# Attention operand staging: reversed part order for queries, dim-major head layout, merged stack loads, and max-row stores moved to the sync queue

A Trainium2 kernel in raw Bass, reviewed for correctness before it was run.

## The reference

~~~python
import numpy as np
import jax
import jax.numpy as jnp
def _softmax(x, axis=-1):
    return jax.nn.softmax(x, axis=axis)
def _gelu(x):
    return jax.nn.gelu(x, approximate=True)
def _silu(x):
    return jax.nn.silu(x)
def _sigmoid(x):
    return jax.nn.sigmoid(x)
def _layernorm(x, axis=-1, eps=1e-05):
    m = jnp.mean(x, axis=axis, keepdims=True)
    v = jnp.var(x, axis=axis, keepdims=True)
    return (x - m) / jnp.sqrt(v + eps)
def _scatter_add(tgt, idx, src, axis=0):
    return tgt.at[idx].add(src)
def _segment_sum(src, seg, n):
    return jax.ops.segment_sum(src, seg, n)
kernel_name = 'mk_recurrent_d1_jaxref_r4_1ab953'
def setup_inputs(seed: int=0):
    np.random.seed(seed)
    _w = jnp.asarray
    def _L0_attn_setup():
        import jax, jax.numpy as jnp
        import numpy as np
        D_MODEL = 256
        NUM_HEADS = 16
        HEAD_DIM = D_MODEL // NUM_HEADS
        SCALE = float(np.sqrt(HEAD_DIM))
        def _xavier(key, shape):
            fan_out, fan_in = shape
            lim = float(np.sqrt(6.0 / (fan_in + fan_out)))
            return jax.random.uniform(key, shape, jnp.float32, -lim, lim)
        key = jax.random.key(seed)
        kx, kqkv, ko = jax.random.split(key, 3)
        B, T = (2, 512)
        x = jax.random.normal(kx, (B, T, D_MODEL), jnp.float32)
        W_qkv = _xavier(kqkv, (3 * D_MODEL, D_MODEL))
        b_qkv = jnp.zeros((3 * D_MODEL,), jnp.float32)
        W_o = _xavier(ko, (D_MODEL, D_MODEL))
        b_o = jnp.zeros((D_MODEL,), jnp.float32)
        return {'x': x, 'W_qkv': W_qkv, 'b_qkv': b_qkv, 'W_o': W_o, 'b_o': b_o}
    _L0_attn_in = _L0_attn_setup()
    def _L0_ffn_setup():
        import jax, jax.numpy as jnp
        import numpy as np
        E = 16
        K = 4
        NG = 4
        TG = 2
        SCALE = 2.5
        NORM_TOPK = True
        H = 256
        I = 128
        SH_I = I * 2
        B, S = (2, 512)
        key = jax.random.key(seed)
        ks = jax.random.split(key, 9)
        def w(k, shape, fan_in):
            return jax.random.normal(k, shape, jnp.float32) * (1.0 / np.sqrt(fan_in))
        return {'hidden_states': jax.random.normal(ks[0], (B, S, H), jnp.float32), 'gate_w': w(ks[1], (E, H), H), 'gate_bias': jnp.zeros((E,), jnp.float32), 'Wg': w(ks[2], (E, I, H), H), 'Wu': w(ks[3], (E, I, H), H), 'Wd': w(ks[4], (E, H, I), I), 'Ws_g': w(ks[5], (SH_I, H), H), 'Ws_u': w(ks[6], (SH_I, H), H), 'Ws_d': w(ks[7], (H, SH_I), SH_I)}
    _L0_ffn_in = _L0_ffn_setup()
    _d = {'L0_attn_x': _L0_attn_in['x'], 'L0_attn_W_qkv': _L0_attn_in['W_qkv'], 'L0_attn_b_qkv': _L0_attn_in['b_qkv'], 'L0_attn_W_o': _L0_attn_in['W_o'], 'L0_attn_b_o': _L0_attn_in['b_o'], 'L0_ffn_gate_w': _L0_ffn_in['gate_w'], 'L0_ffn_gate_bias': _L0_ffn_in['gate_bias'], 'L0_ffn_Wg': _L0_ffn_in['Wg'], 'L0_ffn_Wu': _L0_ffn_in['Wu'], 'L0_ffn_Wd': _L0_ffn_in['Wd'], 'L0_ffn_Ws_g': _L0_ffn_in['Ws_g'], 'L0_ffn_Ws_u': _L0_ffn_in['Ws_u'], 'L0_ffn_Ws_d': _L0_ffn_in['Ws_d']}
    _x0 = _d['L0_attn_x']
    _d['L0_attn_x'] = jax.random.normal(jax.random.fold_in(jax.random.key(seed), 1), (4, 1024, 256), dtype=_x0.dtype)
    del _x0
    return _d
def reference(L0_attn_x, L0_attn_W_qkv, L0_attn_b_qkv, L0_attn_W_o, L0_attn_b_o, L0_ffn_gate_w, L0_ffn_gate_bias, L0_ffn_Wg, L0_ffn_Wu, L0_ffn_Wd, L0_ffn_Ws_g, L0_ffn_Ws_u, L0_ffn_Ws_d):
    def _L0_attn_ref(x, W_qkv, b_qkv, W_o, b_o):
        import jax, jax.numpy as jnp
        import numpy as np
        D_MODEL = 256
        NUM_HEADS = 16
        HEAD_DIM = D_MODEL // NUM_HEADS
        SCALE = float(np.sqrt(HEAD_DIM))
        def _xavier(key, shape):
            fan_out, fan_in = shape
            lim = float(np.sqrt(6.0 / (fan_in + fan_out)))
            return jax.random.uniform(key, shape, jnp.float32, -lim, lim)
        B, T, C = x.shape
        qkv = x @ W_qkv.T + b_qkv
        qkv = qkv.reshape(B, T, 3, NUM_HEADS, HEAD_DIM)
        qkv = jnp.transpose(qkv, (2, 0, 3, 1, 4))
        Q, K, V = (qkv[0], qkv[1], qkv[2])
        scores = jnp.einsum('bhqd,bhkd->bhqk', Q, K) / SCALE
        attn = jax.nn.softmax(scores, axis=-1)
        out = jnp.einsum('bhqk,bhkd->bhqd', attn, V)
        out = jnp.transpose(out, (0, 2, 1, 3)).reshape(B, T, C)
        return out @ W_o.T + b_o
    def _L0_ffn_ref(hidden_states, gate_w, gate_bias, Wg, Wu, Wd, Ws_g, Ws_u, Ws_d):
        import jax, jax.numpy as jnp
        import numpy as np
        E = 16
        K = 4
        NG = 4
        TG = 2
        SCALE = 2.5
        NORM_TOPK = True
        H = 256
        I = 128
        SH_I = I * 2
        B, S = (2, 512)
        x = hidden_states
        b, s, h = x.shape
        n = b * s
        xf = x.reshape(n, h)
        logits = xf @ gate_w.T
        scores = jax.nn.sigmoid(logits)
        sfc = scores + gate_bias
        epg = E // NG
        grp = sfc.reshape(n, NG, epg)
        g_scores = jax.lax.top_k(grp, 2)[0].sum(-1)
        _, gidx = jax.lax.top_k(g_scores, TG)
        gmask = jax.nn.one_hot(gidx, NG, dtype=sfc.dtype).sum(1)
        emask = jnp.repeat(gmask, epg, axis=1)
        masked = jnp.where(emask > 0, sfc, -jnp.inf)
        _, topk_idx = jax.lax.top_k(masked, K)
        topk_w = jnp.take_along_axis(scores, topk_idx, axis=1)
        if K > 1 and NORM_TOPK:
            topk_w = topk_w / (topk_w.sum(-1, keepdims=True) + 1e-20)
        topk_w = topk_w * SCALE
        cw = (jax.nn.one_hot(topk_idx, E, dtype=topk_w.dtype) * topk_w[..., None]).sum(1)
        hg = jnp.einsum('nh,eih->nei', xf, Wg)
        hu = jnp.einsum('nh,eih->nei', xf, Wu)
        act = jax.nn.silu(hg) * hu
        y = jnp.einsum('nei,ne,ehi->nh', act, cw, Wd)
        shared = jax.nn.silu(xf @ Ws_g.T) * (xf @ Ws_u.T) @ Ws_d.T
        y = y + shared
        return (x + y.reshape(b, s, h)).astype(hidden_states.dtype)
    x = L0_attn_x
    xn = _layernorm(x, axis=-1)
    s = _L0_attn_ref(xn, L0_attn_W_qkv, L0_attn_b_qkv, L0_attn_W_o, L0_attn_b_o)
    g = _silu(_L0_ffn_ref(xn, L0_ffn_gate_w, L0_ffn_gate_bias, L0_ffn_Wg, L0_ffn_Wu, L0_ffn_Wd, L0_ffn_Ws_g, L0_ffn_Ws_u, L0_ffn_Ws_d))
    x = x + s * g
    return x
_drawn_inputs = setup_inputs
def setup_inputs(seed=0):
    import zlib
    import numpy as np
    out = dict(_drawn_inputs(seed))
    spreads = {'L0_attn_b_qkv': (0.0, 0.1), 'L0_attn_b_o': (0.0, 0.1), 'L0_ffn_gate_bias': (0.0, 0.1)}
    factors = {}
    for name, (base, spread) in spreads.items():
        noise = np.random.default_rng([zlib.crc32(name.encode()), seed]).standard_normal(out[name].shape)
        drawn = base * np.exp(spread * noise) if base else spread * noise
        out[name] = jnp.asarray(drawn.astype(out[name].dtype))
    for name, factor in factors.items():
        out[name] = (out[name] * factor).astype(out[name].dtype)
    return out
~~~

## The kernel before

This version passed the check below.

Parts that the change does not touch are left out, as marked.

~~~python
from contextlib import ExitStack
import concourse.bass as bass
from concourse import mybir
F32 = mybir.dt.float32
F32R = mybir.dt.float32r
BF16 = mybir.dt.bfloat16
ALU = mybir.AluOpType
ACT = mybir.ActivationFunctionType
AX = mybir.AxisListType
P = 128
NB, T, D = 4, 1024, 256
HEADS, HD = 16, 16
N = NB * T
TILES = N // P
TB = T // P
KC = D // P
E, TOPK, NG, TG = 16, 4, 4, 2
EPG = E // NG
I = 128
NE = E + 2
CH = 512
CT = CH // P
CPB = T // CH
HPG = 4
GROUPS = NB * HEADS // HPG
GPB = HEADS // HPG
VW = HD + 1
KT = T // P
PARTS = 3
STACK = 6 * HD
ROWS = STACK + PARTS
EPS = 1e-5
ROUTE_SCALE = 2.5
PRODUCTS = [(0, 0), (1, 0), (2, 0), (0, 1), (1, 1), (0, 2)]
def ds(start, size):
    return bass.ds(start, size)
class Link:
    def __init__(self, eng, sem, start=0):
        self.eng, self.sem, self.start, self.n = eng, sem, start, 0
    def put(self, ins):
        ins.then_inc(self.sem, 1)
        self.n += 1
    def wait(self):
        self.eng.wait_ge(self.sem, self.start + self.n)
    def __call__(self, ins):
        self.put(ins)
        self.wait()
def project_and_ffn(nc, t, scr, xg, ident):
    with ExitStack() as ctx:
        sb = lambda name, shape, dt=F32: ctx.enter_context(nc.sbuf_tensor(name, shape, dt))
        sem = lambda name: ctx.enter_context(nc.semaphore(name))
        wqk32 = sb("wqk32", [P, KC, 2 * D])
        wqk = [sb(f"wqk{i}", [P, KC, 2 * D], F32R) for i in range(2)]
        wvg = sb("wvg_sb", [P, KC, D + E])
        bqk = sb("bqk_sb", [P, 4])
        bv = sb("bv_sb", [P, D])
        gbias = sb("gbias_sb", [P, E])
# ... lines 58 to 61 left out
        xT = [sb(f"xT{i}", [P, KC, N], F32R) for i in range(2)]
        qk32 = sb("qk32", [P, 2, CH])
        rest = sb("rest", [P, 2, CH])
        parts = sb("parts", [P, 2, PARTS, CH], BF16)
        vst = sb("vst", [P, GPB, KT, HPG, VW])
        logit = sb("logit", [P, TILES, E])
        score = sb("score", [P, TILES, E])
# ... lines 69 to 74 left out
        WG, WU, WD = 0, KC * I, 2 * KC * I
# ... lines 76 to 80 left out
        gu = ctx.enter_context(nc.psum_tensor("gu", [P, 4, 512], F32))
        yy = ctx.enter_context(nc.psum_tensor("yy", [P, 4, 512], F32))
        PASSES = [(0, 0), (1, 0), (0, 1)]
# ... lines 84 to 99 left out
        we_high = sem("we_high")
        we_ready = sem("we_ready")
        g_ready, u_ready = sem("g_ready"), sem("u_ready")
        silu_done, act_done = sem("silu_done"), sem("act_done")
        act_high, act_low = sem("act_high"), sem("act_low")
        y_ready, y_added = sem("y_ready"), sem("y_added")
        block = ctx.enter_context(nc.Block())
        CHUNKS = N // CH
        PAIRS = NE // 2
        PAIR_STEPS = 2 * CHUNKS
        STEPS = PAIRS * PAIR_STEPS
        SPLIT_AT = 2
        QK_AT = {4 * m + 1: m for m in range(4)}
        def v_bank(k):
            return (yy, gu)[k % 4 // 2][:, 2 + k % 2]
        def tile_of(c):
            return (c % NB * CPB + c // NB) * CT
        @block.sync
        def _(sp):
            xv = t["x"].rearrange("(t p) d -> p t d", p=P)
            sp.dma_start(xg[:, 0:TB, :], xv[:, 0:TB, :]).then_inc(x_first, 16)
            sp.dma_start(wvg[:], t["wvg"]).then_inc(w_in, 16)
            sp.dma_start(bqk[:], t["bqk"]).then_inc(w_in, 16)
            sp.dma_start(bv[:], t["bv"].to_broadcast([P, D])).then_inc(w_in, 16)
            sp.dma_start(gbias[:], t["gbias"].to_broadcast([P, E])).then_inc(w_in, 16)
            for b in range(1, NB):
                if b > 1:
                    sp.wait_ge(x_rest, 16 * (b - 1))
                sp.dma_start(xg[:, b * TB:(b + 1) * TB, :], xv[:, b * TB:(b + 1) * TB, :]).then_inc(x_rest, 16)
                if b == 1:
                    sp.dma_start(wqk32[:], t["wqk"]).then_inc(w_in, 16)
                    for i in range(2):
                        sp.dma_start(we32[:, i], t["we"][i]).then_inc(we_in[i], 16)
            sp.sem_inc(v_stored, 16)
            for s in parts_stored:
                sp.sem_inc(s, 32)
            with sp.Fori(0, NB) as b:
                sp.wait_ge(v_copied, TB * b + TB + 4)
                sp.dma_start(scr["v"][ds(b * GPB, GPB)].rearrange("g p n -> p g n"),
                             vst[:].rearrange("p g k j w -> p g (k j w)")).then_inc(v_stored, 16)
            def load_expert(pair, i):
                sp.wait_ge(we_ready, 2 * pair + i + 1)
                sp.dma_start(we32[:, i], t["we"][ds(2 * pair + i, 1)].rearrange("a p n -> p (a n)"))\
                    .then_inc(we_in[i], 16)
            def store_parts(pair, m):
                sp.wait_ge(split_done, 4 * (pair - 1) + m + 1)
                for i in range(2):
                    sp.dma_start(
                        scr["qk"][ds(GPB * (pair - 1) + (m % 2) * 2 + i, 1), m // 2].rearrange(
                            "a s r t -> r (a s) t"),
                        parts[64 * i:64 * i + 64, m % 2],
                    ).then_inc(parts_stored[m % 2], 16)
            load_expert(1, 0)
            load_expert(1, 1)
            with sp.Fori(1, PAIRS - 1) as pair:
                load_expert(pair + 1, 0)
                store_parts(pair, 0)
# ... lines 157 to 162 left out
            for s in parts_stored:
                sp.wait_ge(s, 32 + 2 * 32 * CHUNKS)
        @block.gpsimd
        def _(pool):
            nc.gpsimd.memset(ident[:], 0.0).then_inc(ident_zero, 1)
            pool.wait_ge(ident_zero, 1)
            nc.gpsimd.affine_select(out=ident[:], in_=ident[:], compare_op=ALU.not_equal, fill=1.0, base=0,
                                    pattern=[[-1, P]], channel_multiplier=1).then_inc(ident_ready, 1)
            pool.sem_inc(xT_ready, 2)
            with pool.Fori(0, NB) as b:
                for half in range(CPB):
                    pool.wait_ge(xT_high, 2 * b + half + 1)
                    cols = ds((half * NB + b) * CH, CH)
                    nc.gpsimd.tensor_tensor(xT[1][:, :, cols], xTb[:, :, half * CH:(half + 1) * CH],
                                            xT[0][:, :, cols].bitcast(F32), ALU.subtract).then_inc(xT_ready, 1)
            def ffn_pair(pair, first=False):
                for q in range(PAIR_STEPS):
                    n = pair * PAIR_STEPS + q
                    if not (first and q == 0):
                        pool.wait_ge(act_high, n)
                        h = (q - 1) % 2
                        nc.gpsimd.tensor_tensor(act[1][:, h], act32[:, h], act[0][:, h].bitcast(F32),
                                                ALU.subtract).then_inc(act_low, 1)
                    if not first and q - 1 in QK_AT:
                        m = QK_AT[q - 1]
                        pool.wait_ge(qk_copied, 4 * (pair - 1) + m + 1 + 2)
                        nc.gpsimd.tensor_tensor(rest[:, m % 2], qk32[:, m % 2], parts[:, m % 2, 0], ALU.subtract)\
                            .then_inc(rest_ready, 1)
                    if not first and q - 2 in QK_AT:
                        m = QK_AT[q - 2]
                        pool.wait_ge(mid_ready, 4 * (pair - 1) + m + 1)
                        nc.gpsimd.tensor_tensor(parts[:, m % 2, 2], rest[:, m % 2], parts[:, m % 2, 1],
                                                ALU.subtract).then_inc(split_done, 1)
            ffn_pair(0, first=True)
            with pool.Fori(1, PAIRS) as pair:
                ffn_pair(pair)
            pool.wait_ge(act_high, STEPS)
            nc.gpsimd.tensor_tensor(act[1][:, 1], act32[:, 1], act[0][:, 1].bitcast(F32), ALU.subtract)\
                .then_inc(act_low, 1)
        @block.scalar
        def _(a):
            a.sem_inc(qk_copied, 2)
            a.sem_inc(silu_done, 1)
            def std(b):
                a.wait_ge(var_ready, b + 1)
                nc.scalar.activation(ln[:, 3], ln[:, 4], ACT.Sqrt).then_inc(std_ready, 1)
            def turned_x(b, last):
                a.wait_ge(xn_ready, b + 1)
                a.wait_ge(t_done, 2 * b + 1)
                nc.scalar.copy(xnb[:], xg[:, ds(b * TB, TB), :]).then_inc(xnb_ready, 1)
                for half in range(CPB):
                    a.wait_ge(t_done, 2 * b + half + 2)
                    a.wait_ge(xT_ready, 2 * b + half + 1)
                    turned = yy[:, 0:KC, :] if half == 0 else gu[:, 0:KC, :]
                    nc.scalar.copy(xTb[:, :, half * CH:(half + 1) * CH], turned).then_inc(xTb_ready, 1)
                    nc.scalar.copy(xT[0][:, :, ds((half * NB + b) * CH, CH)], turned).then_inc(xT_high, 1)
                    if half == 0 and not last:
                        std(b + 1)
            std(0)
            with a.Fori(0, NB - 1) as b:
                turned_x(b, False)
            turned_x(NB - 1, True)
            def high_weights(pair, i):
                a.wait_ge(we_in[i], 16 * (pair + 1))
                if not (isinstance(pair, int) and pair == 0 and i == 0):
                    a.wait_ge(y_ready, (2 * pair + i - 1) * CHUNKS + 2)
                nc.scalar.copy(we[0][:, i], we32[:, i]).then_inc(we_high, 1)
            high_weights(0, 0)
            a.wait_ge(w_in, 80)
            nc.scalar.copy(wqk[0][:], wqk32[:]).then_inc(wqk_high, 1)
            a.wait_ge(v_copied, TILES + 4)
            nc.scalar.activation(score[:], logit[:], ACT.Sigmoid).then_inc(sig_ready, 1)
            def ffn_pair(pair, first=False, last=False):
                for q in range(PAIR_STEPS):
                    n = pair * PAIR_STEPS + q
                    if q == SPLIT_AT:
                        high_weights(pair, 1)
                    if q == CHUNKS + SPLIT_AT and not last:
                        high_weights(pair + 1, 0)
                    if not (first and q == 0):
                        a.wait_ge(act_done, n + 2)
                        a.wait_ge(y_ready, n)
                        nc.scalar.copy(act[0][:, (q - 1) % 2], act32[:, (q - 1) % 2]).then_inc(act_high, 1)
                    if not first and q - 1 in QK_AT:
                        m = QK_AT[q - 1]
                        a.wait_ge(qk_ready, 4 * (pair - 1) + m + 1)
                        a.wait_ge(parts_stored[m % 2], 32 * (2 * (pair - 1) + m // 2 + 1))
                        nc.scalar.activation(qk32[:, m % 2], gu[:, 2 + m % 2], ACT.Identity, bias=bqk[:, m:m + 1])
                        nc.scalar.activation(parts[:, m % 2, 0], gu[:, 2 + m % 2], ACT.Identity,
                                             bias=bqk[:, m:m + 1]).then_inc(qk_copied, 1)
                    if not first and q - 2 in QK_AT:
                        m = QK_AT[q - 2]
                        a.wait_ge(rest_ready, 4 * (pair - 1) + m + 1)
                        nc.scalar.copy(parts[:, m % 2, 1], rest[:, m % 2]).then_inc(mid_ready, 1)
                    a.wait_ge(g_ready, n + 1)
                    a.wait_ge(act_done, n + 1)
                    nc.scalar.activation(sg[:, q % 2], gu[:, 0], ACT.Silu).then_inc(silu_done, 1)
            ffn_pair(0, first=True)
            with a.Fori(1, PAIRS - 1) as pair:
                ffn_pair(pair)
            ffn_pair(PAIRS - 1, last=True)
            a.wait_ge(act_done, STEPS + 2)
            a.wait_ge(y_ready, STEPS)
            nc.scalar.copy(act[0][:, 1], act32[:, 1]).then_inc(act_high, 1)
        @block.vector
        def _(v):
# ... lines 269 to 274 left out
            LN_LINKS = 12
            def layernorm(b):
# ... lines 277 to 281 left out
                link.put(nc.vector.tensor_tensor(ln[:, 0], even[:, :, 1], odd[:, :, 1], ALU.add))
                link.put(nc.vector.tensor_tensor(ln[:, 1], even[:, :, 1], odd[:, :, 1], ALU.subtract))
                link(nc.vector.tensor_tensor(ln[:, 2], even[:, :, 2], odd[:, :, 2], ALU.add))
                link.put(nc.vector.scalar_tensor_tensor(ln[:, 5], ln[:, 1], 0.25, ln[:, 1], ALU.mult, ALU.mult))
# ... lines 286 to 294 left out
                for k in range(TB):
                    row = xg[:, ds(b * TB + k, 1), :].rearrange("p a d -> p (a d)")
                    ins = nc.vector.tensor_scalar(row, row, ln[:, 0, k:k + 1], ln[:, 7, k:k + 1],
                                                  ALU.subtract, ALU.mult)
                ins.then_inc(xn_ready, 1)
                v.wait_ge(xn_ready, b + 1)
                assert link.n == LN_LINKS, link.n
            def add_rank(link, vals, cmp, count, width, d):
                n = width - d
                link(nc.vector.tensor_tensor(cmp[:, :, 0:n], vals[:, :, 0:n], vals[:, :, d:width], ALU.is_ge))
                link(nc.vector.tensor_tensor(count[:, :, d:width], count[:, :, d:width], cmp[:, :, 0:n], ALU.add))
                link(nc.vector.tensor_tensor(count[:, :, 0:n], count[:, :, 0:n], cmp[:, :, 0:n], ALU.subtract))
            def route_groups(link):
                v.wait_ge(sig_ready, 1)
# ... lines 309 to 411 left out
        def _(pe):
# ... lines 413 to 436 left out
            def three_pass(out, weights, rhs):
                n = 0
                for c in range(KC):
                    for wp, xp in PASSES:
                        ins = nc.tensor.matmul(out, weights(wp, c), rhs(xp, c), start=(n == 0),
                                               stop=(n == KC * len(PASSES) - 1))
                        n += 1
                return ins
            def ffn_pair(pair, first=False):
                for q in range(PAIR_STEPS):
                    n = pair * PAIR_STEPS + q
# ... lines 448 to 450 left out
                    for at, bank, free, count, ready in ((WG, 0, silu_done, n + 1, g_ready),
                                                         (WU, 1, act_done, n + 2, u_ready)):
                        pe.wait_ge(free, count)
                        three_pass(gu[:, bank], lambda wp, c: we[wp][:, i, at + c * I:at + (c + 1) * I],
                                   lambda xp, c: xT[xp][:, c, c0:c0 + CH]).then_inc(ready, 1)
                    if not first and q in QK_AT:
                        m = QK_AT[q]
                        pe.wait_ge(qk_copied, 4 * (pair - 1) + m + 1)
                        three_pass(gu[:, 2 + m % 2], lambda wp, c: wqk[wp][:, c, m * P:(m + 1) * P],
                                   lambda xp, c: xT[xp][:, c, ds((pair - 1) * CH, CH)]).then_inc(qk_ready, 1)
                    if not (first and q == 0):
                        down(n, q)
            def down(n, q):
# ... lines 464 to 466 left out
                for k in range(CT):
                    for m, (wp, ap) in enumerate(PASSES):
                        ins = nc.tensor.matmul(yy[:, 2 * h + k // 2, (k % 2) * D:(k % 2 + 1) * D],
                                               act[ap][:, h, k * P:(k + 1) * P], we[wp][:, i, WD:WD + D],
                                               start=(m == 0), stop=(m == len(PASSES) - 1))
                ins.then_inc(y_ready, 1)
            ffn_pair(0, first=True)
            pe.wait_ge(wqk_ready, 1)
            with pe.Fori(1, PAIRS) as pair:
                ffn_pair(pair)
            down(STEPS, 0)
def attention(nc, t, scr, o_all, xin, ident, x_in):
    with ExitStack() as ctx:
        sb = lambda name, shape, dt=F32: ctx.enter_context(nc.sbuf_tensor(name, shape, dt))
        sem = lambda name: ctx.enter_context(nc.semaphore(name))
        ident16 = sb("ident16", [P, P], BF16)
        qs = sb("qs", [P, 3, HPG, T], BF16)
        ks = sb("ks", [P, 3, HPG, T], BF16)
        vg = sb("vg", [P, 3, KT, HPG, VW])
        NP = 8
# ... lines 487 to 489 left out
        mrest = sb("mrest", [P, 2, TB])
        mparts = sb("mparts", [P, 2, PARTS, TB], BF16)
        mrows = sb("mrows", [PARTS * TB, 2, P], BF16)
        oT = sb("oT", [P, 2, CH])
        rden = sb("rden", [P, CT, HPG])
        sp_ = ctx.enter_context(nc.psum_tensor("s_rows", [P, 2, T], F32))
        xp = ctx.enter_context(nc.psum_tensor("s_cols", [P, 2, CH], F32))
        pv = ctx.enter_context(nc.psum_tensor("pv", [P, CH], F32))
        mp = ctx.enter_context(nc.psum_tensor("turned", [P, CH], F32))
# ... lines 499 to 502 left out
        s_ready, row_max = sem("s_ready"), sem("row_max")
        mx_split = sem("mx_split")
        pool_link = sem("pool_link")
        turned, turned_read = sem("turned_ready"), sem("turned_read")
        rows_in = sem("rows_in")
        x_ready, exp_done = sem("x_ready"), sem("exp_done")
        pv_done = sem("pv_done")
        pv_copied = sem("pv_copied")
        dve_link = sem("dve_link2")
        block = ctx.enter_context(nc.Block())
        STEPS = 2 * KT
        UNITS = HPG * TB
        AHEAD = 2 * STEPS * (HPG - 1) // HPG
        TURN_AT = {1: 0, 5: 1, 9: 2, 13: 3}
        LAST_OUT_AT, OUT_AT = 2, 10
        STACK_DMAS = 2 * len(PRODUCTS) * CPB
        PROLOGUE_TURNS = HPG
        TURNS = HPG + 2
        def turn_of_rows(G, hd):
            if first(G):
                return PROLOGUE_TURNS + [0, 1, 2, 4][hd]
            return PROLOGUE_TURNS - 1 + TURNS * G + [0, 2, 3, 5][hd]
        def turn_of_out(G, qh):
            if exists(G + 1):
                return PROLOGUE_TURNS - 1 + TURNS * G + (4 if qh == 0 else TURNS + 1 - (not exists(G + 2)))
            return PROLOGUE_TURNS - 1 + TURNS * G + (1 if qh == 0 else 2)
        LOOPS = (GROUPS - 4) // 3
        assert LOOPS * 3 == GROUPS - 4
        def over_groups(eng, group):
            group(0, 0, 0)
            with eng.Fori(0, LOOPS) as it:
                group(3 * it + 1, 1, it)
                group(3 * it + 2, 2, it)
                group(3 * it + 3, 0, it + 1)
            for G in range(GROUPS - 3, GROUPS):
                group(G, G % 3, G // 3)
        def first(G):
            return isinstance(G, int) and G == 0
        def exists(G):
            return not isinstance(G, int) or G < GROUPS
        @block.sync
        def _(sp):
            def load(G, u):
                for i, (qp, kp) in enumerate(PRODUCTS):
                    for side, dst, part in ((0, qs, qp), (1, ks, kp)):
                        for half in range(CPB):
                            sp.dma_start(
                                dst[i * HD:(i + 1) * HD, u, :, half * CH:(half + 1) * CH],
                                scr["qk"][ds(half * GROUPS + G, 1), side, part].rearrange(
                                    "a (j d) t -> d (a j) t", j=HPG),
                            ).then_inc(stack_in[u], 16)
                sp.dma_start(vg[:, u].rearrange("p k j w -> p (k j w)"),
                             scr["v"][ds(G, 1)].rearrange("a p n -> p (a n)")).then_inc(v_in[u], 16)
            for u in range(3):
                load(u, u)
            sp.dma_start(xin[:], t["x"].rearrange("(t p) d -> p t d", p=P)).then_inc(x_in, 16)
            with sp.Fori(0, LOOPS) as it:
                for u in range(3):
                    sp.wait_ge(pv_done, STEPS * (3 * it + u + 1) + 2)
                    load(3 * it + u + 3, u)
            sp.wait_ge(pv_done, STEPS * (GROUPS - 3) + 2)
            load(GROUPS - 1, 0)
            sp.wait_ge(x_in, 16)
        @block.gpsimd
        def _(pool):
            nc.gpsimd.memset(ks[STACK:ROWS].rearrange("r u j t -> r (u j t)"), -1.0).then_inc(const_ready, 1)
            pool.wait_ge(const_ready, 3)
            pool.sem_inc(mx_split, 2)
            def split(G, hd):
                i, head = hd % 2, G * HPG + hd
                pool.wait_ge(row_max, G * UNITS + (hd + 1) * TB + 2)
                if isinstance(G, int) and G == 0:
                    if hd >= 2:
                        pool.wait_ge(turned, hd - 1)
                elif isinstance(G, int) and G == 1 and hd < 2:
                    pool.wait_ge(turned, hd + 3)
                elif hd >= 2:
                    pool.wait_ge(turned, turn_of_rows(G - 1, hd - 2) + 1)
                else:
                    pool.wait_ge(turned, turn_of_rows(G - 2, hd + 2) + 1)
                link = Link(pool, pool_link, head * 3)
                link(nc.gpsimd.tensor_tensor(mparts[:, i, 0], mx[:, i], zero[:], ALU.add))
                link(nc.gpsimd.tensor_tensor(mrest[:, i], mx[:, i], mparts[:, i, 0], ALU.subtract))
                link(nc.gpsimd.tensor_tensor(mparts[:, i, 1], mrest[:, i], zero[:], ALU.add))
                nc.gpsimd.tensor_tensor(mparts[:, i, 2], mrest[:, i], mparts[:, i, 1], ALU.subtract)\
                    .then_inc(mx_split, 1)
            for G in range(2):
                for hd in range(HPG):
                    split(G, hd)
            with pool.Fori(2, GROUPS) as G:
                for hd in range(HPG):
                    split(G, hd)
        @block.scalar
        def _(a):
            a.sem_inc(exp_done, 2)
            a.sem_inc(pv_copied, 1)
            def rows(G, u, hd, use):
                a.wait_ge(turned, use + 1)
                if not (isinstance(G, int) and G == 0 and hd == 0):
                    a.wait_ge(rows_in, 16 * (G * HPG + hd))
                nc.scalar.copy(mrows[:, hd % 2], mp[0:PARTS * TB, 0:P // 2].bitcast(BF16))\
                    .then_inc(turned_read, 1)
                a.wait_ge(turned_read, use + 2)
                a.dma_start(qs[STACK:ROWS, u, hd, :].rearrange("r (k q) -> r k q", q=P),
                            mrows[:, hd % 2]).then_inc(rows_in, 16)
            def copy_pv(G, qh):
                r = 2 * G + qh
                a.wait_ge(pv_done, (r + 1) * KT + 2)
                nc.scalar.copy(oT[:, qh], pv[:]).then_inc(pv_copied, 1)
            def group(G, u, use):
                for s in range(STEPS):
                    for j in range(HPG):
                        n = G * (STEPS * HPG) + s * HPG + j
                        a.wait_ge(x_ready, n + 1)
                        a.wait_ge(pv_done, G * STEPS + s + 1)
                        nc.scalar.activation(prob[:, (s % 2) * HPG + j], xp[:, j % 2], ACT.Exp,
                                             scale=1.0 / HD ** 0.5).then_inc(exp_done, 1)
                        if j == 1 and s == 0 and not first(G):
                            copy_pv(G - 1, 1)
                        if j == 1 and s == KT:
                            copy_pv(G, 0)
                    if s in TURN_AT and exists(G + 1):
                        hd = TURN_AT[s]
                        rows(G + 1, (u + 1) % 3, hd, turn_of_rows(G, hd))
            for hd in range(HPG):
                rows(0, 0, hd, hd)
            over_groups(a, group)
            copy_pv(GROUPS - 1, 1)
        @block.vector
        def _(v):
            nc.vector.memset(pv[:], 0.0).then_inc(const_ready, 1)
            nc.vector.memset(zero[:], 0.0).then_inc(const_ready, 1)
            nc.vector.tensor_copy(ident16[:], ident[:]).then_inc(ident16_ready, 1)
            v.sem_inc(row_max, 2)
            v.sem_inc(turned_read, 1)
            def unit(G, n):
                hd, k = n // TB, n % TB
                if k == 0:
                    v.wait_ge(mx_split, G * HPG + hd + 1)
                v.wait_ge(s_ready, G * UNITS + n + 1)
                nc.vector.tensor_reduce(mx[:, hd % 2, k:k + 1], sp_[:, n % 2, :], AX.X, ALU.max)\
                    .then_inc(row_max, 1)
            def out(G, qh):
                link = Link(v, dve_link, 2 * G + qh)
                v.wait_ge(turned, turn_of_out(G, qh) + 1)
                cols = mp[:].rearrange("p (k j c) -> p k j c", k=CT, j=HPG)
                link(nc.vector.reciprocal(rden[:], cols[:, :, :, HD]))
                nc.vector.tensor_tensor(
                    o_all[:, ds(G, 1), qh * CT:(qh + 1) * CT, :].rearrange("p a k (j d) -> p (a k) j d", j=HPG),
                    cols[:, :, :, 0:HD], rden[:].unsqueeze(3).broadcast_to([P, CT, HPG, HD]), ALU.mult)\
                    .then_inc(turned_read, 1)
            def group(G, u, use):
                for s in range(STEPS):
                    for n in (2 * s, 2 * s + 1):
                        X, n = (G + 1, n + TB) if n < AHEAD else (G + 2, n - AHEAD)
                        if exists(X):
                            unit(X, n)
                    if s == LAST_OUT_AT and not first(G):
                        out(G - 1, 1)
                    if s == OUT_AT:
                        out(G, 0)
            for n in range(UNITS + TB):
                unit(n // UNITS, n % UNITS)
            over_groups(v, group)
            out(GROUPS - 1, 1)
        @block.tensor
        def _(pe):
            pe.sem_inc(pv_done, 2)
            pe.wait_ge(const_ready, 3)
            pe.wait_ge(ident16_ready, 1)
            def unit(G, u, n):
                hd, k = n // TB, n % TB
                pe.wait_ge(row_max, G * UNITS + n + 1)
                for kh in range(T // CH):
                    ins = nc.tensor.matmul(sp_[:, n % 2, kh * CH:(kh + 1) * CH],
                                           qs[0:STACK, u, hd, k * P:(k + 1) * P],
                                           ks[0:STACK, u, hd, kh * CH:(kh + 1) * CH], start=True, stop=True)
                ins.then_inc(s_ready, 1)
            def turn_rows(G, hd, use):
                pe.wait_ge(mx_split, G * HPG + hd + 1 + 2)
                pe.wait_ge(turned_read, use + 1)
                nc.tensor.transpose(mp[0:PARTS * TB, 0:P // 2].bitcast(BF16),
                                    mparts[:, hd % 2].rearrange("p s k -> p (s k)"), ident16[:])\
                    .then_inc(turned, 1)
            def turn_out(G, qh):
                pe.wait_ge(pv_copied, 2 * G + qh + 2)
                pe.wait_ge(turned_read, turn_of_out(G, qh) + 1)
                for k in range(CT):
                    ins = nc.tensor.transpose(mp[:, k * P:(k + 1) * P], oT[:, qh, k * P:(k + 1) * P], ident[:])
                ins.then_inc(turned, 1)
            def scores(G, u, s, j):
                qh, k = s // KT, s % KT
                pe.wait_ge(exp_done, G * (STEPS * HPG) + s * HPG + j + 1)
                ins = nc.tensor.matmul(xp[:, j % 2], ks[0:ROWS, u, j, k * P:(k + 1) * P],
                                       qs[0:ROWS, u, j, qh * CH:(qh + 1) * CH], start=True, stop=True)
                ins.then_inc(x_ready, 1)
                return ins
            def values(G, u, s):
                qh, k = s // KT, s % KT
                pe.wait_ge(exp_done, G * (STEPS * HPG) + s * HPG + HPG + 2)
                if k == 0:
                    pe.wait_ge(pv_copied, 2 * G + qh + 1)
                for j in range(HPG):
                    ins = nc.tensor.matmul(pv[32 * j:32 * j + VW, :], vg[:, u, k, j, :],
                                           prob[:, (s % 2) * HPG + j], start=(k == 0), stop=(k == KT - 1))
                ins.then_inc(pv_done, 1)
            def group(G, u, use):
                for s in range(STEPS):
                    if s == 0:
                        pe.wait_ge(rows_in, 16 * HPG * (G + 1))
                    if s == 1:
                        pe.wait_ge(v_in[u], 16 * (use + 1))
                    scores(G, u, s, 0)
                    scores(G, u, s, 1)
# ... lines 717 to 722 left out
                    for n in (2 * s, 2 * s + 1):
                        X, ahead, n = (G + 1, 1, n + TB) if n < AHEAD else (G + 2, 2, n - AHEAD)
                        if exists(X):
                            if n == 0:
                                pe.wait_ge(stack_in[(u + 2) % 3], STACK_DMAS * 16 * (use + (1 if u == 0 else 2)))
                            unit(X, (u + ahead) % 3, n)
                    if s == LAST_OUT_AT and not first(G):
# ... lines 730 to 734 left out
            for n in range(UNITS + TB):
                if n % UNITS == 0:
                    pe.wait_ge(stack_in[n // UNITS], STACK_DMAS * 16)
                unit(n // UNITS, n // UNITS, n % UNITS)
                if n % TB == TB - 1 and n >= TB:
# ... lines 740 to 743 left out
def project_out(nc, t, xg, o_all, xin, ident):
    with ExitStack() as ctx:
        sb = lambda name, shape, dt=F32: ctx.enter_context(nc.sbuf_tensor(name, shape, dt))
        sem = lambda name: ctx.enter_context(nc.semaphore(name))
# ... lines 748 to 753 left out
        tp = ctx.enter_context(nc.psum_tensor("tp", [P, 2, KC, CH], F32))
        spj = ctx.enter_context(nc.psum_tensor("spj", [P, 2, CT, D], F32))
# ... lines 756 to 763 left out
        CHUNKS = N // CH
# ... lines 765 to 774 left out
        def _(pool):
            for c in range(CHUNKS):
                pool.wait_ge(s_biased, c + 1)
                pool.wait_ge(gate_ready, c + 1)
                nc.gpsimd.tensor_tensor(res[:, c % 2], res[:, c % 2], gate[:, c % 2], ALU.mult).then_inc(gated, 1)
        @block.scalar
        def _(a):
            def gather(c):
# ... lines 783 to 785 left out
                nc.scalar.copy(heads[:, c % 2].rearrange("p k (g w) -> p k g w", g=GPB),
                               o_all[:, b * GPB:(b + 1) * GPB, first:first + CT, :].rearrange("p g k w -> p k g w"))\
                    .then_inc(heads_ready, 1)
            gather(0)
# ... lines 790 to 847 left out
def build(nc, t):
    with ExitStack() as ctx:
        xg = ctx.enter_context(nc.sbuf_tensor("xg", [P, TILES, D], F32))
        ident = ctx.enter_context(nc.sbuf_tensor("ident", [P, P], F32))
        scr = {
            "qk": nc.dram_tensor("qk_parts", [CPB * GROUPS, 2, PARTS, HPG * HD, CH], BF16).ap(),
            "v": nc.dram_tensor("v_ones", [GROUPS, P, KT * HPG * VW], F32).ap(),
        }
        project_and_ffn(nc, t, scr, xg, ident)
        o_all = ctx.enter_context(nc.sbuf_tensor("o_all", [P, GROUPS, TB, HPG * HD], F32))
        xin = ctx.enter_context(nc.sbuf_tensor("xin", [P, TILES, D], F32))
        x_in = ctx.enter_context(nc.semaphore("x_in"))
        attention(nc, t, scr, o_all, xin, ident, x_in)
        project_out(nc, t, xg, o_all, xin, ident)
def kernel(**inputs):
    import numpy as np
    import concourse.bacc as bacc
    from concourse.bass_utils import run_bass_kernel_spmd
    a = {k[3:]: np.asarray(v) for k, v in inputs.items()}
    def by_contraction(w):
        return np.ascontiguousarray(w.T.reshape(KC, P, -1).transpose(1, 0, 2))
    def experts(w, shared):
        w = np.concatenate([shared.reshape(-1, I, D), w])
        return w.transpose(0, 2, 1).reshape(-1, KC, P, I).transpose(0, 2, 1, 3).reshape(-1, P, KC * I)
    wd = np.concatenate([a["ffn_Ws_d"].T.reshape(-1, I, D), a["ffn_Wd"].transpose(0, 2, 1)])
    arrays = {
        "x": a["attn_x"].reshape(N, D),
        "wqk": by_contraction(a["attn_W_qkv"][0:2 * D]),
        "wvg": by_contraction(np.concatenate([a["attn_W_qkv"][2 * D:], a["ffn_gate_w"]])),
        "bqk": np.ascontiguousarray(a["attn_b_qkv"][0:2 * D].reshape(4, P).T),
        "bv": a["attn_b_qkv"][2 * D:].reshape(1, D),
        "gbias": a["ffn_gate_bias"].reshape(1, E),
        "we": np.concatenate([experts(a["ffn_Wg"], a["ffn_Ws_g"]), experts(a["ffn_Wu"], a["ffn_Ws_u"]), wd], 2),
        "wo": by_contraction(a["attn_W_o"]),
        "bo": a["attn_b_o"].reshape(1, D),
    }
    nc = bacc.Bacc("TRN2", target_bir_lowering=False, num_devices=1)
    t = {k: nc.dram_tensor(f"{k}_dram", v.shape, F32, kind="ExternalInput").ap() for k, v in arrays.items()}
    t["out"] = nc.dram_tensor("out_dram", (N, D), F32, kind="ExternalOutput").ap()
    build(nc, t)
    r = run_bass_kernel_spmd(nc, [{f"{k}_dram": v for k, v in arrays.items()}], core_ids=[0])
    return r.results[0]["out_dram"].reshape(NB, T, D)
~~~

## The change

The six bf16 partial products of Q·K are re-expressed as three runs of consecutive parts. Query parts are stored low-to-high and key parts high-to-low, so one DMA fills several stacked blocks and each group needs 12 stack loads instead of 24. Permuting the Q/K weight rows and bias to (group, dim, head) order makes each load's DRAM source contiguous. The DMAs that write the max rows move from the scalar queue to the sync queue, and the scalar engine now waits only for the store two rows back, so `mrows` works as a real double buffer.

~~~diff
--- before.py
+++ after.py
@@ -30,9 +30,9 @@
 STACK = 6 * HD
 ROWS = STACK + PARTS
 EPS = 1e-5
 ROUTE_SCALE = 2.5
-PRODUCTS = [(0, 0), (1, 0), (2, 0), (0, 1), (1, 1), (0, 2)]
+RUNS = [(0, 0, 0, 3), (3, 1, 0, 2), (5, 2, 0, 1)]
 def ds(start, size):
     return bass.ds(start, size)
 class Link:
     def __init__(self, eng, sem, start=0):
@@ -111,8 +111,10 @@
         SPLIT_AT = 2
         QK_AT = {4 * m + 1: m for m in range(4)}
         def v_bank(k):
             return (yy, gu)[k % 4 // 2][:, 2 + k % 2]
+        def high(m):
+            return PARTS - 1 if m < 2 else 0
         def tile_of(c):
             return (c % NB * CPB + c // NB) * CT
         @block.sync
         def _(sp):
@@ -185,14 +187,14 @@
                                                 ALU.subtract).then_inc(act_low, 1)
                     if not first and q - 1 in QK_AT:
                         m = QK_AT[q - 1]
                         pool.wait_ge(qk_copied, 4 * (pair - 1) + m + 1 + 2)
-                        nc.gpsimd.tensor_tensor(rest[:, m % 2], qk32[:, m % 2], parts[:, m % 2, 0], ALU.subtract)\
+                        nc.gpsimd.tensor_tensor(rest[:, m % 2], qk32[:, m % 2], parts[:, m % 2, high(m)], ALU.subtract)\
                             .then_inc(rest_ready, 1)
                     if not first and q - 2 in QK_AT:
                         m = QK_AT[q - 2]
                         pool.wait_ge(mid_ready, 4 * (pair - 1) + m + 1)
-                        nc.gpsimd.tensor_tensor(parts[:, m % 2, 2], rest[:, m % 2], parts[:, m % 2, 1],
+                        nc.gpsimd.tensor_tensor(parts[:, m % 2, PARTS - 1 - high(m)], rest[:, m % 2], parts[:, m % 2, 1],
                                                 ALU.subtract).then_inc(split_done, 1)
             ffn_pair(0, first=True)
             with pool.Fori(1, PAIRS) as pair:
                 ffn_pair(pair)
@@ -247,9 +249,9 @@
                         m = QK_AT[q - 1]
                         a.wait_ge(qk_ready, 4 * (pair - 1) + m + 1)
                         a.wait_ge(parts_stored[m % 2], 32 * (2 * (pair - 1) + m // 2 + 1))
                         nc.scalar.activation(qk32[:, m % 2], gu[:, 2 + m % 2], ACT.Identity, bias=bqk[:, m:m + 1])
-                        nc.scalar.activation(parts[:, m % 2, 0], gu[:, 2 + m % 2], ACT.Identity,
+                        nc.scalar.activation(parts[:, m % 2, high(m)], gu[:, 2 + m % 2], ACT.Identity,
                                              bias=bqk[:, m:m + 1]).then_inc(qk_copied, 1)
                     if not first and q - 2 in QK_AT:
                         m = QK_AT[q - 2]
                         a.wait_ge(rest_ready, 4 * (pair - 1) + m + 1)
@@ -514,9 +516,9 @@
         UNITS = HPG * TB
         AHEAD = 2 * STEPS * (HPG - 1) // HPG
         TURN_AT = {1: 0, 5: 1, 9: 2, 13: 3}
         LAST_OUT_AT, OUT_AT = 2, 10
-        STACK_DMAS = 2 * len(PRODUCTS) * CPB
+        STACK_DMAS = 2 * len(RUNS) * CPB
         PROLOGUE_TURNS = HPG
         TURNS = HPG + 2
         def turn_of_rows(G, hd):
             if first(G):
@@ -542,27 +544,35 @@
             return not isinstance(G, int) or G < GROUPS
         @block.sync
         def _(sp):
             def load(G, u):
-                for i, (qp, kp) in enumerate(PRODUCTS):
-                    for side, dst, part in ((0, qs, qp), (1, ks, kp)):
-                        for half in range(CPB):
+                for half in range(CPB):
+                    for row, qp, kp, n in RUNS:
+                        for side, dst, part in ((0, qs, qp), (1, ks, kp)):
                             sp.dma_start(
-                                dst[i * HD:(i + 1) * HD, u, :, half * CH:(half + 1) * CH],
-                                scr["qk"][ds(half * GROUPS + G, 1), side, part].rearrange(
-                                    "a (j d) t -> d (a j) t", j=HPG),
+                                dst[row * HD:(row + n) * HD, u, :, half * CH:(half + 1) * CH],
+                                scr["qk"][ds(half * GROUPS + G, 1), side, part:part + n].rearrange(
+                                    "a s (d j) t -> (a s d) j t", j=HPG),
                             ).then_inc(stack_in[u], 16)
                 sp.dma_start(vg[:, u].rearrange("p k j w -> p (k j w)"),
                              scr["v"][ds(G, 1)].rearrange("a p n -> p (a n)")).then_inc(v_in[u], 16)
             for u in range(3):
                 load(u, u)
             sp.dma_start(xin[:], t["x"].rearrange("(t p) d -> p t d", p=P)).then_inc(x_in, 16)
-            with sp.Fori(0, LOOPS) as it:
-                for u in range(3):
-                    sp.wait_ge(pv_done, STEPS * (3 * it + u + 1) + 2)
-                    load(3 * it + u + 3, u)
-            sp.wait_ge(pv_done, STEPS * (GROUPS - 3) + 2)
-            load(GROUPS - 1, 0)
+            def store_rows(G, u, hd, use):
+                sp.wait_ge(turned_read, use + 2)
+                sp.dma_start(qs[STACK:ROWS, u, hd, :].rearrange("r (k q) -> r k q", q=P),
+                             mrows[:, hd % 2]).then_inc(rows_in, 16)
+            def group(G, u, use):
+                if not first(G) and exists(G + 2):
+                    sp.wait_ge(pv_done, STEPS * G + 2)
+                    load(G + 2, (u + 2) % 3)
+                if exists(G + 1):
+                    for hd in range(HPG):
+                        store_rows(G + 1, (u + 1) % 3, hd, turn_of_rows(G, hd))
+            for hd in range(HPG):
+                store_rows(0, 0, hd, hd)
+            over_groups(sp, group)
             sp.wait_ge(x_in, 16)
         @block.gpsimd
         def _(pool):
             nc.gpsimd.memset(ks[STACK:ROWS].rearrange("r u j t -> r (u j t)"), -1.0).then_inc(const_ready, 1)
@@ -595,17 +605,14 @@
         @block.scalar
         def _(a):
             a.sem_inc(exp_done, 2)
             a.sem_inc(pv_copied, 1)
-            def rows(G, u, hd, use):
+            def rows(G, hd, use):
                 a.wait_ge(turned, use + 1)
-                if not (isinstance(G, int) and G == 0 and hd == 0):
-                    a.wait_ge(rows_in, 16 * (G * HPG + hd))
+                if not (first(G) and hd < 2):
+                    a.wait_ge(rows_in, 16 * (G * HPG + hd - 1))
                 nc.scalar.copy(mrows[:, hd % 2], mp[0:PARTS * TB, 0:P // 2].bitcast(BF16))\
                     .then_inc(turned_read, 1)
-                a.wait_ge(turned_read, use + 2)
-                a.dma_start(qs[STACK:ROWS, u, hd, :].rearrange("r (k q) -> r k q", q=P),
-                            mrows[:, hd % 2]).then_inc(rows_in, 16)
             def copy_pv(G, qh):
                 r = 2 * G + qh
                 a.wait_ge(pv_done, (r + 1) * KT + 2)
                 nc.scalar.copy(oT[:, qh], pv[:]).then_inc(pv_copied, 1)
@@ -622,11 +629,11 @@
                         if j == 1 and s == KT:
                             copy_pv(G, 0)
                     if s in TURN_AT and exists(G + 1):
                         hd = TURN_AT[s]
-                        rows(G + 1, (u + 1) % 3, hd, turn_of_rows(G, hd))
+                        rows(G + 1, hd, turn_of_rows(G, hd))
             for hd in range(HPG):
-                rows(0, 0, hd, hd)
+                rows(0, hd, hd)
             over_groups(a, group)
             copy_pv(GROUPS - 1, 1)
         @block.vector
         def _(v):
@@ -865,17 +872,19 @@
     from concourse.bass_utils import run_bass_kernel_spmd
     a = {k[3:]: np.asarray(v) for k, v in inputs.items()}
     def by_contraction(w):
         return np.ascontiguousarray(w.T.reshape(KC, P, -1).transpose(1, 0, 2))
+    def by_dim(w):
+        return w.reshape(2 * GPB, HPG, HD, -1).transpose(0, 2, 1, 3).reshape(w.shape)
     def experts(w, shared):
         w = np.concatenate([shared.reshape(-1, I, D), w])
         return w.transpose(0, 2, 1).reshape(-1, KC, P, I).transpose(0, 2, 1, 3).reshape(-1, P, KC * I)
     wd = np.concatenate([a["ffn_Ws_d"].T.reshape(-1, I, D), a["ffn_Wd"].transpose(0, 2, 1)])
     arrays = {
         "x": a["attn_x"].reshape(N, D),
-        "wqk": by_contraction(a["attn_W_qkv"][0:2 * D]),
+        "wqk": by_contraction(by_dim(a["attn_W_qkv"][0:2 * D])),
         "wvg": by_contraction(np.concatenate([a["attn_W_qkv"][2 * D:], a["ffn_gate_w"]])),
-        "bqk": np.ascontiguousarray(a["attn_b_qkv"][0:2 * D].reshape(4, P).T),
+        "bqk": np.ascontiguousarray(by_dim(a["attn_b_qkv"][0:2 * D]).reshape(4, P).T),
         "bv": a["attn_b_qkv"][2 * D:].reshape(1, D),
         "gbias": a["ffn_gate_bias"].reshape(1, E),
         "we": np.concatenate([experts(a["ffn_Wg"], a["ffn_Ws_g"]), experts(a["ffn_Wu"], a["ffn_Ws_u"]), wd], 2),
         "wo": by_contraction(a["attn_W_o"]),
~~~

## The check

The check is the build for the chip, then a run in the instruction-level simulator with its race detector on. The run must end, and the outputs must be finite and agree with the reference within bounds. The ways it can end:

A. it passes
B. a data race: two accesses to the same memory (SBUF, PSUM or DRAM) that nothing orders, a PSUM bank conflict among them
C. a semaphore race: a wait that different increments can meet, or an increment or clear that is not ordered with a wait and can change what the wait sees
D. deadlock or hang: instructions wait on each other for ever, whether the build finds the cycle, the simulator stops, or the run times out
E. NaN or inf turns up in an output or on the way
F. wrong values: finite, but they differ from the reference by more than the check allows
G. a read of memory that was never written or still holds another tile's data, or an access out of bounds
H. the build refuses the kernel: no space, an operand or instruction that the hardware rules do not allow, or a check of the builder such as low-precision accumulation
I. the chip stops the program with an error

## The review, before the run

**Products.** `high(m)` puts the high part of q (m < 2) in slot 2 and of k in slot 0. The low part goes to `PARTS - 1 - high(m)`, which is slot 0 for q and slot 2 for k; the middle part stays in slot 1. Run (0,0,0,3) gives low·high, mid·mid and high·low. Run (3,1,0,2) gives mid·high and high·mid. Run (5,2,0,1) gives high·high. These are the same six products, on partitions 0–47, 48–79 and 80–95. Safe.

**Layout.** `by_dim` reshapes 512 rows as 8×4×16 and swaps head with dim, so row r of a group is d·4+j. The load splits `(d j)` with j=4. In `(a s d)`, the s stride 64·512 equals 16·(4·512), so the dims merge; `a` has size 1, as in the earlier rearranges. The bias gets the same permutation, and V is untouched. Safe.

**Stack counts.** `load` issues 2 halves × 3 runs × 2 sides = 12 DMAs, and `STACK_DMAS = 2 * len(RUNS) * CPB` = 12. Safe.

**Sync schedule.** Trips G = 1..13 load groups 3..15 into slot `(u + 2) % 3`, after `pv_done >= STEPS * G + 2`, meaning group G−1 has finished. That is the old condition. Stores cover groups 0..15, 64 in all. PE needs the rows of G at its step 0, and sync stored them on trip G−1. PE needs the stack of G+2 at s=12 of group G, and sync issues that load before that trip's stores. No cycle found.

**`parts` reuse.** It is still gated by `parts_stored[m % 2]`, one semaphore per slot, always waited to its full total. Safe.

**`turned_read`.** PE serialises every turn, so sync's wait for `use + 2` implies that the scalar copy into `mrows` is done. The read-after-write on `mrows` is ordered.

**`rows_in`, the least trusted place.** Before, the scalar engine waited for `16 * (G * HPG + hd)`, every earlier row store, so at most one store was outstanding. Now it waits for `16 * (G * HPG + hd - 1)`, one store fewer. `store_rows` on sync waits only on `turned_read` and never on `rows_in`.

In the prologue, copies 0 and 1 skip the wait (`first(G) and hd < 2`), so stores 0 and 1 can both be in flight. Copy 2 overwrites `mrows[:, 0]`, which store 0 reads, and it waits for `rows_in >= 16`. That value is meant to say that store 0 is finished, but store 1's 16 satisfies it equally well. Nothing orders store 0's completion before store 1's issue.

Later groups repeat this. PE's step-0 wait for `16 * HPG * (G + 1)` drains the previous group, which makes hd 0 and 1 safe. At hd=2 the threshold is 16·(4G+1), with stores 4G and 4G+1 both possibly outstanding. At hd=3 it is 16·(4G+2), with the same ambiguity.

Sharing the sync queue does not help. The Trainium skill's DMA page says that completion is not FIFO per issuing engine, and that two in-flight DMAs on one semaphore can meet a threshold before the first has landed. It also says an HWDGE copy on k engines posts 16−k at once. If the 24-row source and 3-row destination give k=3, two issued stores already contribute 26, which exceeds 16 with nothing landed.

The rest of the kernel avoids this shape. `stack_in[u]`, `v_in[u]`, `we_in[i]` and `parts_stored[m % 2]` are one per slot. The `x_rest` loads drain the previous DMA before issuing the next (`sp.wait_ge(x_rest, 16 * (b - 1))`). Only `rows_in` now has two DMAs outstanding under an intermediate threshold.

In simulated time the stores are probably far apart, since eight units of max work separate the prologue turns, so values would likely come out right. A detector based on ordering would still object. It would most likely object at the wait, with the overwrite of `mrows` as the resulting data race.

Chances: A 14%, B 7%, C 73%, D 2%, E 0.5%, F 1.5%, G 0.5%, H 1%, I 0.5%.

Forecast: C.

## The result

The version failed with a semaphore race.

~~~text
SemaphoreRace: Activation (I-3918) waits for semaphore $155 rows_in >= 16, which can be met by SP (I-3437) (incremented it to 16) and also by SP (I-3439) (incremented it to 32): on hardware the wait may pass after either.
~~~

## The repair

A later version passed the same check. Against the failing version:

~~~diff
--- before.py
+++ after.py
@@ -500,19 +500,19 @@
         mp = ctx.enter_context(nc.psum_tensor("turned", [P, CH], F32))
         ident16_ready = sem("ident16_ready")
         const_ready = sem("const_ready")
         stack_in = [sem(f"stack_in{u}") for u in range(3)]
         v_in = [sem(f"v_in{u}") for u in range(3)]
         s_ready, row_max = sem("s_ready"), sem("row_max")
         mx_split = sem("mx_split")
         pool_link = sem("pool_link")
         turned, turned_read = sem("turned_ready"), sem("turned_read")
-        rows_in = sem("rows_in")
+        rows_in = [sem(f"rows_in{i}") for i in range(2)]
         x_ready, exp_done = sem("x_ready"), sem("exp_done")
         pv_done = sem("pv_done")
         pv_copied = sem("pv_copied")
         dve_link = sem("dve_link2")
         block = ctx.enter_context(nc.Block())
         STEPS = 2 * KT
         UNITS = HPG * TB
         AHEAD = 2 * STEPS * (HPG - 1) // HPG
         TURN_AT = {1: 0, 5: 1, 9: 2, 13: 3}
@@ -555,19 +555,19 @@
                             ).then_inc(stack_in[u], 16)
                 sp.dma_start(vg[:, u].rearrange("p k j w -> p (k j w)"),
                              scr["v"][ds(G, 1)].rearrange("a p n -> p (a n)")).then_inc(v_in[u], 16)
             for u in range(3):
                 load(u, u)
             sp.dma_start(xin[:], t["x"].rearrange("(t p) d -> p t d", p=P)).then_inc(x_in, 16)
             def store_rows(G, u, hd, use):
                 sp.wait_ge(turned_read, use + 2)
                 sp.dma_start(qs[STACK:ROWS, u, hd, :].rearrange("r (k q) -> r k q", q=P),
-                             mrows[:, hd % 2]).then_inc(rows_in, 16)
+                             mrows[:, hd % 2]).then_inc(rows_in[hd % 2], 16)
             def group(G, u, use):
                 if not first(G) and exists(G + 2):
                     sp.wait_ge(pv_done, STEPS * G + 2)
                     load(G + 2, (u + 2) % 3)
                 if exists(G + 1):
                     for hd in range(HPG):
                         store_rows(G + 1, (u + 1) % 3, hd, turn_of_rows(G, hd))
             for hd in range(HPG):
                 store_rows(0, 0, hd, hd)
@@ -603,19 +603,19 @@
                 for hd in range(HPG):
                     split(G, hd)
         @block.scalar
         def _(a):
             a.sem_inc(exp_done, 2)
             a.sem_inc(pv_copied, 1)
             def rows(G, hd, use):
                 a.wait_ge(turned, use + 1)
                 if not (first(G) and hd < 2):
-                    a.wait_ge(rows_in, 16 * (G * HPG + hd - 1))
+                    a.wait_ge(rows_in[hd % 2], 16 * (2 * G + hd // 2))
                 nc.scalar.copy(mrows[:, hd % 2], mp[0:PARTS * TB, 0:P // 2].bitcast(BF16))\
                     .then_inc(turned_read, 1)
             def copy_pv(G, qh):
                 r = 2 * G + qh
                 a.wait_ge(pv_done, (r + 1) * KT + 2)
                 nc.scalar.copy(oT[:, qh], pv[:]).then_inc(pv_copied, 1)
             def group(G, u, use):
                 for s in range(STEPS):
                     for j in range(HPG):
@@ -710,19 +710,20 @@
                 if k == 0:
                     pe.wait_ge(pv_copied, 2 * G + qh + 1)
                 for j in range(HPG):
                     ins = nc.tensor.matmul(pv[32 * j:32 * j + VW, :], vg[:, u, k, j, :],
                                            prob[:, (s % 2) * HPG + j], start=(k == 0), stop=(k == KT - 1))
                 ins.then_inc(pv_done, 1)
             def group(G, u, use):
                 for s in range(STEPS):
                     if s == 0:
-                        pe.wait_ge(rows_in, 16 * HPG * (G + 1))
+                        for i in range(2):
+                            pe.wait_ge(rows_in[i], 16 * (HPG // 2) * (G + 1))
                     if s == 1:
                         pe.wait_ge(v_in[u], 16 * (use + 1))
                     scores(G, u, s, 0)
                     scores(G, u, s, 1)
                     if s > 0:
                         values(G, u, s - 1)
                     elif not first(G):
                         values(G - 1, (u + 2) % 3, STEPS - 1)
                     scores(G, u, s, 2)
~~~

## Why

**The lines.** Three pieces combine. The scalar engine's guard became `a.wait_ge(rows_in, 16 * (G * HPG + hd - 1))`, skipped when `first(G) and hd < 2`. The stores moved into `store_rows` on sync, where the only wait is `sp.wait_ge(turned_read, use + 2)`. Both slots of `mrows` still report to one semaphore through `.then_inc(rows_in, 16)`.

**Before the change.** The scalar engine waited for `16 * (G * HPG + hd)`, the sum of every earlier store, and then issued its own store. At each wait no increment beyond the threshold had been issued, so the value could mean only one thing.

**The order of events in the failing version:**

1. Copy 0 fills `mrows[:, 0]`, and sync issues store 0.
2. Copy 1 skips the `rows_in` wait and fills `mrows[:, 1]`. Its `turned_read` increment lets sync issue store 1. Nothing here waits for store 0 to finish.
3. Copy 2 will overwrite `mrows[:, 0]`, so it must know that store 0 is finished. It waits for 16·(0·4 + 2 − 1) = 16.

Both stores may be in flight, and each adds 16. Either one alone brings the semaphore to 16.

**Matching the message.** A wait on `rows_in` for 16 occurs once in the attention code. G=0, hd=3 waits for 32, group 1 starts at 48, and the tensor engine starts at 64. So I-3918 belongs to copy 2 of the prologue. I-3437 and I-3439 made the first and second increments, to 16 and 32, which are prologue stores 0 and 1.

**The repair.** All its hunks belong to one change.

- `rows_in = [sem(f"rows_in{i}") for i in range(2)]` with `.then_inc(rows_in[hd % 2], 16)` gives each slot its own count.
- `a.wait_ge(rows_in[hd % 2], 16 * (2 * G + hd // 2))` waits for every earlier store of that slot. Each group makes two stores per slot, so 2G + hd//2 is the number already made.
- The slot's next store needs the `turned_read` increment of the copy behind this very wait. No increment past the threshold can therefore have been issued.
- The tensor engine now waits for `16 * (HPG // 2) * (G + 1)` on both semaphores. That is 32 per slot per group, replacing 64 on one.

This cures the fault: the wait now proves that the store reading the slot has finished. It also keeps what the change was for, since the stores of the two slots may still overlap.

The query and key part order, `RUNS`, `by_dim` and the sync load schedule are untouched by the repair, and the later version passed. They had no part in the failure.

A shorter alternative is to restore the old threshold on the scalar engine, at the cost of the overlap (not run).

**Not settled.** The tool reported one wait. The waits for hd=3 and for hd=2 of later groups have the same form, but no message about them is shown. Nothing shown says whether the failing version's values were right in the simulator.

## On a chip

The hazard is real on a chip: the Trainium skill's DMA page says that completion is not FIFO per issuing engine and that two in-flight DMAs sharing a semaphore can meet a threshold before the first has landed, so copy 2 could overwrite `mrows[:, 0]` while store 0 still reads it. From the code, the stored rows are a per-query shift that the division by column `HD` largely cancels, so the damage might show only where a wrong maximum makes `Exp` overflow or underflow. Whether the stores ever come close enough together to collide is not shown.

## The review in hindsight

The review forecast the right letter and named the exact wait. The deciding step was to put the numbers into the prologue: copies 0 and 1 skip the guard, stores 0 and 1 can both be outstanding, and copy 2 waits for 16, which "store 1's 16 satisfies it equally well". The tool's message says the same, with increments to 16 and 32.

Two supporting steps held up. The review checked that `store_rows` waits only on `turned_read`, and so never on an earlier store. It also refused the idea that a shared sync queue orders completions. Its comparison with `stack_in[u]` and `parts_stored[m % 2]`, one semaphore per slot, pointed at the shape the repair took.

It closed the part order, head permutation and load counts as safe, and the repaired version passed with all of them unchanged. No real flaw stands out. It stopped short of noting that a wrong maximum mostly cancels in the normalisation, which gives a second reason why values alone might not have exposed the fault.

## What to carry to other kernels

When a wait is relaxed from "all earlier DMAs" to "all but the last", list which DMAs can be in flight at that wait. If more increments can have been issued than the threshold counts, and nothing orders the issue of the extra DMAs after the completion of the counted ones, the value no longer says which DMA finished. In that case, use one semaphore per buffer slot, check that each threshold equals the full sum that can have been issued on it by then, and split every consumer's wait to match. Issuing the DMAs from one queue does not replace this, because the Trainium skill's DMA page says that completion is not FIFO per issuing engine.
